# A change to a kernel

A Trainium2 kernel in raw Bass. Each change is traced through the code before it is run; then its result is given, and at the end why.

## The inputs

From the reference program:

~~~python
kernel_name = 'mk_sandwich_d1_jaxref_r8_333c8b'
~~~

The reference program's inputs, by name, type and shape:

~~~text
L0_attn_hidden_states: float32 [2, 1024, 512]
L0_attn_Wq: float32 [512, 4096]
L0_attn_Wk: float32 [512, 1024]
L0_attn_Wv: float32 [512, 1024]
L0_attn_Wo: float32 [4096, 512]
L0_ffn_w1: float32 [1376, 512]
L0_ffn_w2: float32 [1376, 512]
L0_ffn_w3: float32 [512, 1376]
~~~

## The kernel

This version passes the check below. Parts that the changes do not touch are left out, as marked.

~~~python
from contextlib import ExitStack
import numpy as np
import concourse.bass as bass
from concourse import mybir
F32 = mybir.dt.float32
F16 = mybir.dt.float16
BF16 = mybir.dt.bfloat16
ALU = mybir.AluOpType
ACT = mybir.ActivationFunctionType
AX = mybir.AxisListType
P = 128
HID = 512
NC = HID // P
HEADS, KVH = 32, 8
GRP = HEADS // KVH
BATCH, SEQ, WIN = 2, 1024, 64
TILES = BATCH * SEQ // P
TPB = SEQ // P
STEP = 4
TURNS = KVH * TILES
STEPS = TURNS // STEP
# ... lines 22 to 24 left out
QW = GRP * P
KVW = 2 * P
WW = QW + KVW + HID
WSCALE = 256.0
HSCALE = 16.0
ATT_SCALE = float(P) ** -0.5
EPS = 1e-5
# ... lines 32 to 34 left out
NF4_PIECE = 512
NF4_REST = NF4_COLS - STEPS * NF4_PIECE
# ... lines 37 to 43 left out
class Tile:
    def __init__(self, i, p):
        self.i, self.p = i, p
    def real(self):
        return not isinstance(self.i, int) or 0 <= STEP * self.i + self.p < TURNS
# ... lines 49 to 53 left out
def wait_tile(eng, sem, t, back=0):
    v = t.count() - back
    if isinstance(v, int) and v <= 0:
        return
    eng.wait_ge(sem, v)
def turns(eng, last_lag, turn):
    for p in range(STEP):
        turn(Tile(0, p))
    with eng.Fori(1, STEPS) as i:
        for p in range(STEP):
# ... lines 64 to 112 stand in the diff
    wq_v = wq.rearrange("(c p) (k n) -> c k p n", p=P, n=QW)
    wk_v = wk.rearrange("(c p) (k n) -> c k p n", p=P, n=P)
    wv_v = wv.rearrange("(c p) (k n) -> c k p n", p=P, n=P)
    wo_v = wo.rearrange("(k c p) n -> c k p n", p=P, c=GRP)
    wf_v = wf.rearrange("(p n) -> p n", p=P)
    dq_v = dq.rearrange("(p n) -> p n", p=P)
    wf_p = wf_v[:, 0:STEPS * NF4_PIECE].rearrange("p (i n) -> p i n", n=NF4_PIECE)
    dq_p = dq_v[:, 0:STEPS * NF4_PIECE].rearrange("p (i n) -> p i n", n=NF4_PIECE)
    with ExitStack() as whole:
        def sbw(name, shape, dt):
            return whole.enter_context(nc.sbuf_tensor(name, shape, dt))
        def sem(name):
            return whole.enter_context(nc.semaphore(name))
        xh = sbw("xh", [P, NC, TILES, P], F16)
        xl = sbw("xl", [P, NC, TILES, P], F16)
        rows = sbw("rows", [P, TILES, HID], F32)
        ident = sbw("ident", [P, P], F32)
        bank = [whole.enter_context(nc.psum_tensor(f"bank{j}", [P, 512], F32)) for j in range(8)]
        st = sbw("st", [P, TILES, 6], F32)
# ... lines 132 to 159 stand in the diff
        identb = sb("identb", [P, P], BF16)
        cau = sb("cau", [P, 512])
        cum = sb("cum", [P, 130])
        keep = sb("keep", [P, 2])
        raw_qkv = sb("raw_qkv", [P, QW + KVW])
        raw_o = sb("raw_o", [P, HID])
        wh = sb("wh", [P, 8, WW], F16)
        wl = sb("wl", [P, 8, WW], F16)
# ... lines 168 to 185 left out
        krT = sb("krT", [P, 4, WIN])
# ... lines 187 to 203 left out
        f_raw = sb("f_raw", [P, NF4_PIECE])
        f_abs = sb("f_abs", [P, NF4_PIECE])
        f_nrm = sb("f_nrm", [P, NF4_PIECE])
        f_max = sb("f_max", [P, 2, NF4_PIECE // BLK])
        f_safe = sb("f_safe", [P, NF4_PIECE // BLK])
        f_rec = sb("f_rec", [P, NF4_PIECE // BLK])
        f_s = sb("f_s", [P, 8, NF4_PIECE])
        f_acc = sb("f_acc", [P, NF4_PIECE])
        f_dq = sb("f_dq", [P, NF4_PIECE])
        PQ, PKV, X0, X1, SC, SM, PO, PW = bank
        names = """q_done kv_done small_done qrT_done at_done sc_done pt_done u_done qsT_done ktT_done o_done
            wo_done v_ev ke_ev e1_ev l1_ev q_exp dec_ev krT_ev qrT_ev p_exp ktT_ev oT_ev
# ... lines 216 to 221 stand in the diff
        def part_of(job, part):
            lo, hi = part_columns[part]
# ... lines 224 to 236 stand in the diff
                sp.dma_start(raw_qkv[:, 0:QW], wq_v[c, k]).then_inc(s["raw_a"], 16)
                sp.dma_start(raw_qkv[:, QW:QW + P], wk_v[c, k]).then_inc(s["raw_a"], 16)
                sp.dma_start(raw_qkv[:, QW + P:], wv_v[c, k]).then_inc(s["raw_a"], 16)
                if not (isinstance(job, int) and job == 0):
                    sp.wait_ge(s["wo_lo"], job)
                sp.dma_start(raw_o[:], wo_v[c, k]).then_inc(s["raw_b"], 16)
            def load_piece(i, n):
                if not (isinstance(i, int) and i == 0):
                    sp.wait_ge(s["f_nrmd"], n)
                sp.dma_start(f_raw[:], wf_p[:, i, :]).then_inc(s["f_in"], 16)
            def store_piece(i):
# ... lines 248 to 258 stand in the diff
                load_piece(c + 1, c + 1)
                if c:
                    store_piece(c - 1)
            with sp.Fori(1, KVH) as k:
                for c in range(NC):
                    load_weights(c, (k + 1) % KVH, k * NC + (NC + c))
                    load_piece((k * NC + (c + 1)) % STEPS, k * NC + (c + 1))
                    store_piece(k * NC + (c - 1))
            store_piece(STEPS - 1)
            sp.wait_ge(s["f_out"], 16 * STEPS)
# ... lines 269 to 275 stand in the diff
                wait_tile(pool, s["qrope_d"], t)
                nc.gpsimd.tensor_tensor(qc[:, r, :], qc[:, r, :], qs[:, r, :], ALU.add).then_inc(s["qrope_p"], 1)
            def rotate_k(t):
                r = t.p % 2
                wait_tile(pool, s["krope_d"], t)
                nc.gpsimd.tensor_tensor(kc[:, r, :], kc[:, r, :], ks[:, r, :], ALU.add).then_inc(s["krope_p"], 1)
            def softmax_q(t):
                r = t.p % 2
                wait_tile(pool, s["rq_d"], t)
                v = qe[:, r, :].rearrange("p (h n) -> p h n", h=GRP)
                nc.gpsimd.tensor_tensor(v, v, rq[:, r, :].unsqueeze(2).to_broadcast([P, GRP, P]),
                                        ALU.mult).then_inc(s["qn_p"], 1)
            def softmax_p(t):
# ... lines 289 to 291 left out
                nc.gpsimd.tensor_tensor(v, v, rp[:, r, :].unsqueeze(2).to_broadcast([P, GRP, P]),
                                        ALU.mult).then_inc(s["pn_p"], 1)
            def split_low(job, part):
                src, lo, hi, _, high, low, n = part_of(job, part)
                pool.wait_ge(high, n)
                nc.gpsimd.tensor_tensor(wl[:, job % 8, lo:hi], src, wh[:, job % 8, lo:hi], ALU.subtract).then_inc(low, 1)
            def nf4_add(t):
                for k in NF4_STEPS[t.p]:
                    pool.wait_ge(s["f_sd"], t.i * 15 + (k + 1))
                    if k == 1:
                        if not (isinstance(t.i, int) and t.i == 0):
                            pool.wait_ge(s["f_dqd"], t.i)
                        nc.gpsimd.tensor_tensor(f_acc[:], f_s[:, 0, :], f_s[:, 1, :], ALU.add).then_inc(s["f_ad"], 1)
                    elif k > 1:
                        pool.wait_ge(s["f_ad"], t.i * 14 + (k - 1))
                        nc.gpsimd.tensor_tensor(f_acc[:], f_acc[:], f_s[:, k % 8, :], ALU.add).then_inc(s["f_ad"], 1)
# ... lines 308 to 313 stand in the diff
                    rotate_q(l1)
                if t.real():
                    rotate_k(t)
                if l1.real():
                    softmax_q(l1)
                    nf4_add(l1)
                    softmax_p(l1)
                if t.real():
                    split_low(t.i + NC, t.p)
            turns(pool, 1, turn)
        @block.scalar
        def _(act):
            def k_exps(t):
# ... lines 327 to 337 left out
                nc.scalar.activation(kabs[:, r, :], PKV[:, 0:P], ACT.Abs, scale=1.0 / WSCALE).then_inc(s["kabs_ev"], 1)
# ... lines 339 to 342 left out
            def q_exps(t):
# ... lines 344 to 346 left out
                for h in range(GRP):
                    last = nc.scalar.activation(qe[:, r, h * P:(h + 1) * P], PQ[:, h * P:(h + 1) * P], ACT.Exp,
                                                bias=nqm[:, r, h:h + 1], scale=1.0 / WSCALE,
# ... lines 350 to 367 left out
            def p_exps(t):
# ... lines 369 to 371 left out
                for j in range(GRP):
                    last = nc.scalar.activation(pr[:, r, j * P:(j + 1) * P], SC[:, j * P:(j + 1) * P], ACT.Exp,
                                                bias=npm[:, r, j:j + 1], scale=ATT_SCALE,
# ... lines 375 to 388 left out
            def split_high(i, job, part):
                src, lo, hi, scaled, high, _, n = part_of(job, part)
                if part == 0:
                    act.wait_ge(s["raw_a"], (job + 1) * 48)
                if part == 3:
                    act.wait_ge(s["raw_b"], (job + 1) * 16)
                nc.scalar.activation(src, src, ACT.Copy, scale=WSCALE).then_inc(scaled, 1)
                if not (isinstance(i, int) and i <= 0):
                    act.wait_ge(s["q_done"] if part < 3 else s["wo_done"], i * STEP)
                act.wait_ge(scaled, n)
                nc.scalar.activation(wh[:, job % 8, lo:hi], src, ACT.Copy).then_inc(high, 1)
            def copy_o(t):
                wait_tile(act, s["o_done"], t)
                wait_tile(act, s["wo_done"], t, 2)
                nc.scalar.activation(oT[:, t.p % 2].rearrange("p h b n -> p b h n"),
                                     PO[:].rearrange("p (b h n) -> p b h n", b=2, h=GRP), ACT.Copy)\
                    .then_inc(s["oT_ev"], 1)
            def turn(t):
# ... lines 407 to 411 left out
                    decays(l1)
                if t.real():
                    k_exps(t)
                    nf4_abs(t)
                if l1.real():
                    copy_qrT(l1)
                    p_exps(l1)
                if t.real():
# ... lines 420 to 438 stand in the diff
                s4 = src.rearrange("p (h a n) -> p h a n", h=n, a=2)
                d4 = ds.rearrange("p (h a n) -> p h a n", h=n, a=2)
                nc.vector.tensor_tensor(dc.rearrange("p (h n) -> p h n", n=P // 2),
                                        src.rearrange("p (h n) -> p h n", n=P // 2), cos_b(t, 2 * n), ALU.mult)
                nc.vector.tensor_tensor(d4[:, :, 0, :], s4[:, :, 1, :], sin_b(t, 0, n), ALU.mult)
                nc.vector.tensor_tensor(d4[:, :, 1, :], s4[:, :, 0, :], sin_b(t, 1, n), ALU.mult).then_inc(done, 1)
            def use_k(t):
                r = t.p % 2
                wait_tile(dve, s["kv_done"], t)
                nc.vector.tensor_reduce(kmx[:, r, :], PKV[:, 0:P], AX.X, ALU.max).then_inc(s["kmx_d"], 1)
                nc.vector.tensor_scalar(kneg[:, r, :], PKV[:, 0:P], 0.0, 1.0 / WSCALE, ALU.min, ALU.mult)\
                    .then_inc(s["kneg_d"], 1)
                wait_tile(dve, s["kmx_d"], t)
                nc.vector.tensor_scalar(nkm[:, r, :], kmx[:, r, :], -1.0 / WSCALE, None, ALU.mult).then_inc(s["nkm_d"], 1)
                wait_tile(dve, s["small_done"], t, 2)
                rope(t, PKV[:, 0:P], 1, kc[:, r, :], ks[:, r, :], s["krope_d"])
            def log_decay(t):
# ... lines 456 to 458 left out
                nc.vector.tensor_tensor(kneg[:, r, :], kneg[:, r, :], kabs[:, r, :], ALU.subtract).then_inc(s["g_d"], 1)
# ... lines 460 to 498 left out
            def p_sums(t):
# ... lines 500 to 502 left out
                nc.vector.reciprocal(rp[:, r, :], psm[:, r, :]).then_inc(s["rp_d"], 1)
            def mask_gla(t):
                wait_tile(dve, s["at_done"], t)
                wait_tile(dve, s["pa_d"], t, 1)
                nc.vector.tensor_tensor(am[:], X1[:], cau[:], ALU.mult).then_inc(s["am_d"], 1)
            def add_gla(t):
# ... lines 509 to 511 left out
                nc.vector.tensor_tensor(pa[:, t.p % 2, :], X1[:], am[:], ALU.add).then_inc(s["pa_d"], 1)
            def state(t):
                r, nxt = t.p % 2, t.back(-1)
                wait_tile(dve, s["u_done"], t)
                nc.vector.tensor_tensor(su[:], SM[:, 0:P], sr[:, r, :], ALU.add).then_inc(s["su_d"], 1)
                if not nxt.real():
                    return
                wait_tile(dve, s["dec_ev"], nxt)
                scale = edT[:, 1 - r, P:P + 1]
                if nxt.p == 0:
                    nc.vector.tensor_tensor(em[:, 0, :], scale, keep[:, nxt.i % 2:nxt.i % 2 + 1] if isinstance(nxt.i, int)
                                            else keep[:].unsqueeze(2)[:, nxt.i % 2, :], ALU.mult).then_inc(s["em_d"], 1)
                    dve.wait_ge(s["em_d"], nxt.i)
                    scale = em[:, 0, :]
                wait_tile(dve, s["su_d"], t)
# ... lines 527 to 532 stand in the diff
            def nf4(t):
                i = t.i
                if t.p == 0:
                    dve.wait_ge(s["f_in"], i * 16 + 16)
                    raw3 = f_raw[:].rearrange("p (b n) -> p b n", n=BLK)
                    dve.wait_ge(s["f_absd"], i + 1)
                    fmax = f_max[:, i % 2, :]
                    nc.vector.tensor_reduce(fmax, f_abs[:].rearrange("p (b n) -> p b n", n=BLK), AX.X, ALU.max)\
                        .then_inc(s["f_maxd"], 1)
                    dve.wait_ge(s["f_maxd"], i + 1)
                    nc.vector.scalar_tensor_tensor(out=f_safe[:], in0=fmax, scalar=0.0, in1=fmax,
                                                   op0=ALU.is_equal, op1=ALU.add).then_inc(s["f_safed"], 1)
                    dve.wait_ge(s["f_safed"], i + 1)
                    nc.vector.reciprocal(f_rec[:], f_safe[:]).then_inc(s["f_recd"], 1)
# ... lines 547 to 597 left out
            def nf4_rest():
                n = NF4_REST
                b = n // BLK
                blocks = lambda a: a[:, 0:n].rearrange("p (b n) -> p b n", n=BLK)
                spread = lambda a: a[:, 0:b].unsqueeze(2).to_broadcast([P, b, BLK])
                done = 0
                def then(ins):
                    nonlocal done
                    done += 1
                    ins.then_inc(s["f_rest"], 1)
                    dve.wait_ge(s["f_rest"], done)
                dve.wait_ge(s["f_rin"], 16)
                then(nc.vector.scalar_tensor_tensor(out=f_abs[:, 0:n], in0=f_dq[:, 0:n], scalar=-1.0, in1=f_dq[:, 0:n],
                                                    op0=ALU.mult, op1=ALU.max))
                then(nc.vector.tensor_reduce(f_max[:, 1, 0:b], blocks(f_abs), AX.X, ALU.max))
                then(nc.vector.scalar_tensor_tensor(out=f_safe[:, 0:b], in0=f_max[:, 1, 0:b], scalar=0.0,
                                                    in1=f_max[:, 1, 0:b], op0=ALU.is_equal, op1=ALU.add))
                then(nc.vector.reciprocal(f_rec[:, 0:b], f_safe[:, 0:b]))
                then(nc.vector.tensor_tensor(blocks(f_nrm), blocks(f_dq), spread(f_rec), ALU.mult))
                then(nc.vector.tensor_scalar(f_acc[:, 0:n], f_nrm[:, 0:n], float(BOUND[0]), float(DELTA[0]),
                                             ALU.is_gt, ALU.mult))
                for k in range(1, 15):
                    then(nc.vector.tensor_scalar(f_abs[:, 0:n], f_nrm[:, 0:n], float(BOUND[k]), float(DELTA[k]),
                                                 ALU.is_gt, ALU.mult))
# ... lines 622 to 633 stand in the diff
                wait_tile(pe, s["g_d"], t)
                wait_tile(pe, s["krope_p"], t)
                wait_tile(pe, s["ktT_ev"], t, 1)
                nc.tensor.matmul(SM[:, 0:P], cum[:, 0:P], kneg[:, r, :], start=True, stop=True)
                nc.tensor.matmul(SM[:, P:P + 130], kneg[:, r, :], cum[:], start=True, stop=True)
                nc.tensor.transpose(SM[:, 260:260 + P], kc[:, r, :], ident[:]).then_inc(s["small_done"], 1)
            def turn_q(t):
                r = t.p % 2
                wait_tile(pe, s["qrope_p"], t)
                wait_tile(pe, s["qt_d"], t, 1)
                for h in range(GRP):
                    last = nc.tensor.transpose(X0[:, h * P:(h + 1) * P], qc[:, r, h * P:(h + 1) * P], ident[:])
                last.then_inc(s["qrT_done"], 1)
# ... lines 647 to 653 left out
            def project_out(t):
                if t.p == 0:
                    pe.wait_ge(s["wo_lo"], t.i + NC)
# ... lines 657 to 659 left out
                for h in range(GRP):
                    for k, w in enumerate((wh, wl)):
                        last = nc.tensor.matmul(PW[:], oT[:, t.p % 2, h].rearrange("p b n -> p (b n)"),
# ... lines 663 to 665 left out
            def project(t, dst, lo, hi, done):
                sl = slot(t)
                n = 0
                for c in range(NC):
                    for a, w in ((xh, wh), (xh, wl), (xl, wh)):
                        av = a[:].rearrange("p c (g q) n -> p c g q n", q=STEP)[:, c, t_index(t), t.p, :]
                        last = nc.tensor.matmul(dst, av, w[:, sl + c, lo:hi], start=(n == 0), stop=(n == 3 * NC - 1))
# ... lines 673 to 682 left out
            def scores(t):
# ... lines 684 to 688 left out
                low = 1 - r
                for b in range(2):
                    high = 2 + r if b else 3 - r
                    keys = krT[:, low:high + 1:high - low, :]
                    for hp in range(2):
                        j = 2 * b + hp
                        last = nc.tensor.matmul(SC[:, j * P:(j + 1) * P],
# ... lines 696 to 698 left out
            def probabilities(t):
# ... lines 700 to 702 left out
                for j in range(GRP):
                    last = nc.tensor.transpose(X1[:, j * P:(j + 1) * P], pr[:, r, j * P:(j + 1) * P], ident[:])
# ... lines 705 to 713 left out
            def qsT_and_ktT(t):
# ... lines 715 to 717 left out
                for h in range(GRP):
                    last = nc.tensor.transpose(X0[:, h * P:(h + 1) * P], qe[:, r, h * P:(h + 1) * P], ident[:])
# ... lines 720 to 723 left out
            def output(t):
# ... lines 725 to 727 left out
                for b, v in enumerate((vm, va)):
                    last = nc.tensor.matmul(PO[:, b * 256:(b + 1) * 256], v[:, t.p, :], pa[:, r, b * 256:(b + 1) * 256],
# ... lines 730 to 755 left out
def ffn(nc, sem, bank, rows, xh, xl, ident, stats, x_rows, out_rows, dq):
    with ExitStack() as ctx:
        def sb(name, shape, dt=F32):
            return ctx.enter_context(nc.sbuf_tensor(name, shape, dt))
# ... lines 760 to 764 left out
        xn = sb("xn3", [P, STEP, HID])
        wt = sb("wt", [P, 4, HID])
        norms = {"att": stats, "new": [sb("new_st", [P, TILES, 6]), sb("new_mv", [P, TILES, 2]),
                                       sb("new_sd", [P, TILES]), sb("new_rs", [P, TILES])]}
# ... lines 769 to 781 left out
        x_in = [sem(f"res_in{j}") for j in range(2 * STEP)]
# ... lines 783 to 791 left out
        before = [("w12", j) for j in (0, shared, shared + 1)] + [("x", t) for t in range(STEP)]
        later = TILES // STEP - 1
# ... lines 794 to 824 left out
        with nc.Block() as block:
# ... lines 826 to 837 left out
            def _(sp):
                def load_x(t):
                    if t >= 2 * STEP:
                        sp.wait_ge(r["x1"], t - 2 * STEP + 1)
                    sp.dma_start(xr[:, t % (2 * STEP), :], x_rows[:, t, :]).then_inc(x_in[t % (2 * STEP)], 16)
                def load_weights(n):
                    kind, j = jobs[n]
                    if n >= 4:
                        sp.wait_ge(r["turned"], place[jobs[n - 4]] + 1)
                    if kind == "w12":
                        m = min(P, 2 * FFN - j * P)
                        sp.dma_start(wt[0:m, n % 4, :], w12_v[j * P:j * P + m, :]).then_inc(w_in[n % 4], 16)
                    else:
                        m = width(j)
                        sp.dma_start(wt[:, n % 4, 0:m * HID // P].rearrange("p (j n) -> p j n", n=m),
                                     w3_v[:, :, j * P:j * P + m]).then_inc(w_in[n % 4], 16)
                for n in range(3):
                    load_weights(n)
                for t in range(STEP):
                    load_x(t)
                load_weights(3)
                for t in range(STEP, 2 * STEP):
                    load_x(t)
                for n in range(4, len(jobs)):
                    load_weights(n)
                    if n in (5, 8):
                        for t in range(2 * STEP, 3 * STEP) if n == 5 else range(3 * STEP, TILES):
                            load_x(t)
                def group(g):
                    for q in range(STEP):
                        after(sp, f["oa"] if q % 2 else f["o"], STEP // 2, g, q // 2 + 1)
                        out4 = out_rows.rearrange("p (g q) n -> p g q n", q=STEP)
                        sp.dma_start(out4[:, g, q, :], yo[:, q, :]).then_inc(f_out[q], 16)
                groups(sp, group)
                for q in range(STEP):
                    sp.wait_ge(f_out[q], 16 * (TILES // STEP))
            @block.tensor
            def _(pe):
                def turn(item):
# ... lines 877 to 884 left out
                    src, dst, _, _ = shown(item)
                    for c in range(NC):
                        rows_in = src[c].shape[0]
                        last = nc.tensor.transpose(dst[:, c, :], src[c], ident[0:rows_in, 0:rows_in])
                    last.then_inc(r["turned"], 1)
                def hidden(g, c):
                    n = width(c)
                    todo = within[c] if first(g) else []
                    for dst, off, free, done in ((G, 0, "sg", "gate"), (U, FFN, "hf", "up")):
# ... lines 894 to 899 left out
                        for d in range(NC):
                            for a, ww in ((xh, w12h), (xl, w12h), (xh, w12l)):
                                x4 = a[:].rearrange("p c (g q) n -> p c g (q n)", q=STEP)[:, d, g, :]
                                last = nc.tensor.matmul(dst[0:n, :], ww[:, d, off + c * P:off + c * P + n], x4,
# ... lines 904 to 910 left out
                def down(g, c):
# ... lines 912 to 918 left out
                    for q in range(STEP):
                        for k, (a, ww) in enumerate(((hh, w3h), (hh, w3l), (hl, w3h))):
                            last = nc.tensor.matmul(Y[q][:], a[0:n, c % 2, q * P:(q + 1) * P], ww[0:n, c, :],
# ... lines 922 to 935 left out
            def _(act):
                def high(item):
                    act.wait_ge(r["turned"], place[item] + 1)
                    _, src, hi, _ = shown(item)
                    nc.scalar.activation(hi, src, ACT.Copy, scale=1.0 if item[0] == "x" else WSCALE)\
                        .then_inc(r["high"], 1)
                def deviation(kind, lo, hi):
                    sd = norms[kind][2][:, lo * STEP:hi * STEP]
                    act.wait_ge(r[kind + "_var"], hi)
                    nc.scalar.activation(sd, sd, ACT.Sqrt).then_inc(r[kind + "_sd"], 1)
                def normalise(kind, tiles):
                    act.wait_ge(r[kind + "_shift"], 2 if tiles[0] >= STEP else 1)
                    for t in tiles:
                        if kind == "new" and t >= STEP:
                            act.wait_ge(r["turned"], place[("x", t - STEP)] + 1)
                        nc.scalar.activation(xn[:, t % STEP, :] if kind == "new" else rows[:, t, :], rows[:, t, :],
                                             ACT.Identity, scale=norms[kind][3][:, t:t + 1],
                                             bias=shift[kind][:, t:t + 1]).then_inc(r["xn" if kind == "new" else "z"], 1)
                def group(g):
                    for c in range(FC):
# ... lines 956 to 967 left out
                        if first(g) and c >= TURN_FROM:
                            if c == TURN_FROM:
                                deviation("new", 1, later + 1)
                            if c < TURN_FROM + 2 * later:
                                normalise("new", tiles_of(c))
                        after(act, f["hf"], FC, g, c + 1)
                        after(act, f["y"], FC, g, c - 1)
                        nc.scalar.activation(hh[0:n, c % 2, :], hf[0:n, c % 2, :], ACT.Copy).then_inc(f["hh"], 1)
                    after(act, f["var"], 1, g, 1)
                    nc.scalar.activation(ysd[:, :], ysd[:, :], ACT.Sqrt).then_inc(f["sd"], 1)
                    after(act, f["shift"], 1, g, 1)
                    for q in range(1, STEP, 2):
                        after(act, f_out[q], 16, g, 0)
                        nc.scalar.activation(yo[:, q, :], Y[q][:], ACT.Identity, scale=yrs[:, q:q + 1],
                                             bias=ysh[:, q:q + 1]).then_inc(f["za"], 1)
                deviation("att", 0, 1)
                normalise("att", range(STEP))
                for item in before[0:3]:
# ... lines 986 to 994 stand in the diff
                def low(item):
                    dve.wait_ge(r["high"], place[item] + 1)
                    _, src, hi, lo = shown(item)
                    if item[0] == "x":
                        nc.vector.tensor_tensor(lo, src, hi, ALU.subtract).then_inc(r["low"], 1)
                    else:
                        nc.vector.scalar_tensor_tensor(out=lo, in0=src, scalar=WSCALE, in1=hi,
                                                       op0=ALU.mult, op1=ALU.subtract).then_inc(r["low"], 1)
                def statistics(kind, g):
                    st, mv, sd, _ = norms[kind]
                    ts = range(g * STEP, (g + 1) * STEP)
                    for t in ts:
                        if kind == "new":
                            dve.wait_ge(r["x1"], t + 1)
                        nc.vector.bn_stats(st[:, t, :], rows[:, t, :]).then_inc(r[kind + "_st"], 1)
                    for t in ts:
                        dve.wait_ge(r[kind + "_st"], t + 1)
                        nc.vector.bn_aggr(mv[:, t, :], st[:, t, :]).then_inc(r[kind + "_mv"], 1)
                    dve.wait_ge(r[kind + "_mv"], (g + 1) * STEP)
                    eps = EPS * WSCALE * WSCALE if kind == "att" else EPS
                    nc.vector.tensor_scalar(sd[:, g * STEP:(g + 1) * STEP], mv[:, g * STEP:(g + 1) * STEP, 1], eps, None,
                                            ALU.add).then_inc(r[kind + "_var"], 1)
                def scales(kind, lo, hi):
                    _, mv, sd, rs = norms[kind]
                    ts = slice(lo * STEP, hi * STEP)
                    n = 2 if lo else 1
                    dve.wait_ge(r[kind + "_sd"], n)
                    nc.vector.reciprocal(rs[:, ts], sd[:, ts]).then_inc(r[kind + "_rs"], 1)
                    dve.wait_ge(r[kind + "_rs"], n)
                    nc.vector.scalar_tensor_tensor(out=shift[kind][:, ts], in0=mv[:, ts, 0], scalar=-1.0, in1=rs[:, ts],
                                                   op0=ALU.mult, op1=ALU.mult).then_inc(r[kind + "_shift"], 1)
                def group(g):
# ... lines 1027 to 1041 left out
                    for q in range(STEP):
# ... lines 1043 to 1046 left out
                        nc.vector.bn_stats(yst[:, q, :], Y[q][:]).then_inc(f["st"], 1)
                    after(dve, f["st"], STEP, g, STEP)
                    nc.vector.memset(ysd[:, :], 0.0)
                    for q in range(STEP):
                        nc.vector.bn_aggr(ymv[:, q, :], yst[:, q, :]).then_inc(f["mv"], 1)
                    after(dve, f["mv"], STEP, g, STEP)
                    nc.vector.tensor_scalar(ysd[:, :], ymv[:, :, 1], EPS * (WSCALE * HSCALE) ** 2, None, ALU.add)\
                        .then_inc(f["var"], 1)
                    after(dve, f["sd"], 1, g, 1)
                    after(dve, f["za"], STEP // 2, g, 0)
                    nc.vector.reciprocal(yrs[:, :], ysd[:, :]).then_inc(f["rs"], 1)
                    after(dve, f["rs"], 1, g, 1)
                    nc.vector.scalar_tensor_tensor(out=ysh[:, :], in0=ymv[:, :, 0], scalar=-1.0, in1=yrs[:, :],
                                                   op0=ALU.mult, op1=ALU.mult).then_inc(f["shift"], 1)
                    for n, q in enumerate(range(0, STEP, 2)):
                        after(dve, f_out[q], 16, g, 0)
                        nc.vector.tensor_scalar(yo[:, q, :], Y[q][:], ymv[:, q, 0:1], yrs[:, q:q + 1],
                                                ALU.subtract, ALU.mult).then_inc(f["z"], 1)
                    for n, q in enumerate(range(0, STEP, 2)):
                        after(dve, f["z"], STEP // 2, g, n + 1)
# ... lines 1067 to 1082 stand in the diff
                def residual(g):
                    for t in range(g * STEP, (g + 1) * STEP):
                        pool.wait_ge(x_in[t % (2 * STEP)], 16 * (t // (2 * STEP) + 1))
                        pool.wait_ge(r["z"], t + 1)
                        nc.gpsimd.tensor_tensor(rows[:, t, :], rows[:, t, :], xr[:, t % (2 * STEP), :], ALU.add)\
                            .then_inc(r["x1"], 1)
                def group(g):
                    for c in range(FC):
                        n = width(c)
                        after(pool, f["hh"], FC, g, c + 1)
                        after(pool, f["y"], FC, g, c - 1)
                        nc.gpsimd.tensor_tensor(hl[0:n, c % 2, :], hf[0:n, c % 2, :], hh[0:n, c % 2, :], ALU.subtract)\
                            .then_inc(f["hl"], 1)
                        if first(g) and c < later:
                            residual(c + 1)
                    for n, q in enumerate(range(1, STEP, 2)):
                        after(pool, f["za"], STEP // 2, g, n + 1)
                        nc.gpsimd.tensor_tensor(yo[:, q, :], yo[:, q, :], rows_of(g, q), ALU.add).then_inc(f["oa"], 1)
                residual(0)
                groups(pool, group)
def constants():
# ... lines 1104 to 1107 left out
    cos = lay(np.cos(fr).astype(np.float32) / np.float32(WSCALE))
    sn = lay(np.sin(fr).astype(np.float32) / np.float32(WSCALE))
    sin = np.ascontiguousarray(np.stack([-sn, sn], axis=3))
    a = np.arange(P)[:, None] % WIN
    slot = np.arange(P)[None, :]
    win = np.zeros((P, 2, 2, 2, P), np.float32)
# ... lines 1114 to 1121 left out
    win = np.ascontiguousarray(win.reshape(P, 2, 512))
    j = np.arange(P)[:, None]
    i = np.arange(P)[None, :]
    cau = (j <= i).astype(np.float32).reshape(P, 2, 1, WIN)
    cau = np.ascontiguousarray(np.broadcast_to(cau, (P, 2, GRP, WIN)).reshape(P, 512))
    mid = P // 2 - 1
    cum = np.zeros((P, 130), np.float32)
# ... lines 1129 to 1131 left out
    keep = np.ones((P, 2), np.float32)
# ... lines 1133 to 1135 left out
def kernel(L0_attn_hidden_states, L0_attn_Wq, L0_attn_Wk, L0_attn_Wv, L0_attn_Wo, L0_ffn_w1, L0_ffn_w2, L0_ffn_w3):
# ... lines 1137 to 1146 left out
    dq = nc.dram_tensor("dequantised", (3 * FFN * HID,), F32, kind="Internal").ap()
# ... lines 1148 to 1150 left out
~~~

## The check

Each version is built for the chip and then run in the instruction-level simulator with its race detector on. The run must end, and the outputs must be finite and agree with the reference within bounds. A version can fail by a data race, a semaphore race, a deadlock, NaN or inf, wrong values, a read of memory that it has not written, or a refusal by the build. The simulator fills memory that was never written with NaN and refuses most reads of bytes that still belong to an earlier tile.

## Change 1, to the kernel above

~~~diff
--- before.py
+++ after.py
@@ -64,49 +64,6 @@
             turn(Tile(i, p))
     for p in range(last_lag):
         turn(Tile(STEPS, p))
-def norm_tiles(block, nc, src, stats, xn, xh, xl, ident, tp, s, ready):
-    st, mv, sd, rs = stats
-    s_st, s_mv, s_var, s_sd, s_rs, s_xn, s_tp, s_hi, s_lo = s
-    @block.vector
-    def _(dve):
-        for t in range(TILES):
-            dve.wait_ge(*ready(t))
-            nc.vector.bn_stats(st[:, t, :], src[:, t, :]).then_inc(s_st, 1)
-        for t in range(TILES):
-            dve.wait_ge(s_st, t + 1)
-            nc.vector.bn_aggr(mv[:, t, :], st[:, t, :]).then_inc(s_mv, 1)
-        dve.wait_ge(s_mv, TILES)
-        nc.vector.tensor_scalar(sd[:, :], mv[:, :, 1], EPS, None, ALU.add).then_inc(s_var, 1)
-        dve.wait_ge(s_sd, 1)
-        nc.vector.reciprocal(rs[:, :], sd[:, :]).then_inc(s_rs, 1)
-        dve.wait_ge(s_rs, 1)
-        for t in range(TILES + 1):
-            if t < TILES:
-                if t >= 2:
-                    dve.wait_ge(s_tp, t - 1)
-                nc.vector.tensor_scalar(xn[:, t % 2, :], src[:, t, :], mv[:, t, 0:1], rs[:, t:t + 1],
-                                        ALU.subtract, ALU.mult).then_inc(s_xn, 1)
-            if t >= 1:
-                dve.wait_ge(s_hi, t)
-                nc.vector.tensor_tensor(xl[:, :, t - 1, :], tp[(t - 1) % 2][:].rearrange("p (c n) -> p c n", c=NC),
-                                        xh[:, :, t - 1, :], ALU.subtract).then_inc(s_lo, 1)
-    @block.tensor
-    def _(pe):
-        for t in range(TILES):
-            pe.wait_ge(s_xn, t + 1)
-            if t >= 2:
-                pe.wait_ge(s_lo, t - 1)
-            for c in range(NC):
-                last = nc.tensor.transpose(tp[t % 2][:, c * P:(c + 1) * P], xn[:, t % 2, c * P:(c + 1) * P], ident[:])
-            last.then_inc(s_tp, 1)
-    @block.scalar
-    def _(act):
-        act.wait_ge(s_var, 1)
-        nc.scalar.activation(sd[:, :], sd[:, :], ACT.Sqrt).then_inc(s_sd, 1)
-        for t in range(TILES):
-            act.wait_ge(s_tp, t + 1)
-            nc.scalar.activation(xh[:, :, t, :], tp[t % 2][:].rearrange("p (c n) -> p c n", c=NC),
-                                 ACT.Copy).then_inc(s_hi, 1)
 def layer(nc, x, wq, wk, wv, wo, wf, cosc, sinc, winmask, causal, cumsum, identc, keepc, dq, out):
     x_rows = x.rearrange("b (t p) d -> p (b t) d", p=P)
     out_rows = out.rearrange("b (t p) d -> p (b t) d", p=P)
@@ -132,28 +89,16 @@
         mv = sbw("mv", [P, TILES, 2], F32)
         sd = sbw("sd", [P, TILES], F32)
         rs = sbw("rs", [P, TILES], F32)
-        with ExitStack() as ctx:
-            xn = ctx.enter_context(nc.sbuf_tensor("xn", [P, 2, HID], F32))
-            x_in = [sem(f"x_in{j}") for j in range(TILES // STEP)]
-            id_in = sem("id_in")
-            s1 = [sem("ln1_" + n) for n in ("st", "mv", "var", "sd", "rs", "xn", "tp", "hi", "lo")]
-            block = ctx.enter_context(nc.Block())
-            @block.sync
-            def _(sp):
-                sp.dma_start(ident[:], identc).then_inc(id_in, 16)
-                for j in range(TILES // STEP):
-                    g = slice(j * STEP, (j + 1) * STEP)
-                    sp.dma_start(rows[:, g, :], x_rows[:, g, :]).then_inc(x_in[j], 16)
-                sp.wait_ge(id_in, 16)
-            norm_tiles(block, nc, rows, (st, mv, sd, rs), xn, xh, xl, ident, bank, s1, lambda t: (x_in[t // STEP], 16))
-        attention(nc, whole, sem, bank, rows, xh, xl, ident, wq_v, wk_v, wv_v, wo_v, wf_v, wf_p, dq_v, dq_p,
-                  cosc, sinc, winmask, causal, cumsum, keepc)
+        attention(nc, sem, bank, rows, xh, xl, ident, (st, mv, sd, rs), x_rows, wq_v, wk_v, wv_v, wo_v, wf_v, wf_p,
+                  dq_v, dq_p, cosc, sinc, winmask, causal, cumsum, identc, keepc)
         ffn(nc, sem, bank, rows, xh, xl, ident, (st, mv, sd, rs), x_rows, out_rows, dq)
-def attention(nc, whole, sem, bank, acc, xh, xl, ident, wq_v, wk_v, wv_v, wo_v, wf_v, wf_p, dq_v, dq_p,
-              cosc, sinc, winmask, causal, cumsum, keepc):
+def attention(nc, sem, bank, rows, xh, xl, ident, stats, x_rows, wq_v, wk_v, wv_v, wo_v, wf_v, wf_p, dq_v, dq_p,
+              cosc, sinc, winmask, causal, cumsum, identc, keepc):
     with ExitStack() as ctx:
         def sb(name, shape, dt=F32):
             return ctx.enter_context(nc.sbuf_tensor(name, shape, dt))
+        xn = sb("xn", [P, STEP, HID])
+        xshift = sb("xshift", [P, TILES])
         cos = sb("cos", [P, 2, STEP, P // 2])
         sin = sb("sin", [P, 2, STEP, 2, P // 2])
         win = sb("win", [P, 2, 512], BF16)
@@ -216,6 +161,7 @@
             kmx_d nkm_d kabs_ev kneg_d krope_d g_d rks_d kt_d qmx_d nqm_d qrope_d rq_d qt_d pmx_d npm_d
             rp_d am_d pa_d su_d em_d sr_d acc_d qrope_p krope_p qn_p pn_p
             wqk_sc wqk_hi wqk_lo wo_sc wo_hi wo_lo raw_a raw_b consts z_id
+            x_st x_mv x_var x_sd x_rs x_shift x_norm x_turned x_hi x_lo zeroed id_in
             f_in f_absd f_maxd f_safed f_recd f_nrmd f_sd f_ad f_dqd f_out f_rin f_rest f_rout""".split()
         s = {n: sem("s_" + n) for n in names}
         part_columns = ((0, 256), (256, 512), (512, 768), (QW + KVW, WW))
@@ -224,13 +170,16 @@
             src = raw_qkv[:, lo:hi] if part < 3 else raw_o[:]
             kind, n = ("wqk", job * 3 + (part + 1)) if part < 3 else ("wo", job + 1)
             return src, lo, hi, s[kind + "_sc"], s[kind + "_hi"], s[kind + "_lo"], n
+        x_in = [sem(f"x_in{g}") for g in range(TILES // STEP)]
+        x_bank = bank[0:2]
+        acc = rows
         t_index = lambda t: t.i % (TILES // STEP)
         block = ctx.enter_context(nc.Block())
         @block.sync
         def _(sp):
-            for dst, src in ((cos[:], cosc), (sin[:], sinc), (f_s[:, 0:2, :], winmask), (cau[:], causal), (cum[:], cumsum),
-                             (keep[:], keepc)):
-                sp.dma_start(dst, src).then_inc(s["consts"], 16)
+            def load_x(g):
+                ts = slice(g * STEP, (g + 1) * STEP)
+                sp.dma_start(rows[:, ts, :], x_rows[:, ts, :]).then_inc(x_in[g], 16)
             def load_weights(c, k, job):
                 if not (isinstance(job, int) and job == 0):
                     sp.wait_ge(s["wqk_lo"], job * 3)
@@ -248,11 +197,20 @@
                 sp.wait_ge(s["f_dqd"], i + 1)
                 sp.dma_start(dq_p[:, i, :], f_dq[:]).then_inc(s["f_out"], 16)
             sp.dma_start(f_dq[:, 0:NF4_REST], wf_v[:, STEPS * NF4_PIECE:]).then_inc(s["f_rin"], 16)
+            load_x(0)
+            sp.dma_start(ident[:], identc).then_inc(s["id_in"], 16)
+            load_x(1)
             load_weights(0, 0, 0)
+            for g in range(2, TILES // STEP):
+                load_x(g)
+            load_weights(1, 0, 1)
+            for dst, src in ((cos[:], cosc), (sin[:], sinc), (f_s[:, 0:2, :], winmask), (cau[:], causal), (cum[:], cumsum),
+                             (keep[:], keepc)):
+                sp.dma_start(dst, src).then_inc(s["consts"], 16)
+            for job in range(2, NC):
+                load_weights(job, 0, job)
             sp.wait_ge(s["f_rest"], 5 + 29 + 1)
             sp.dma_start(dq_v[:, STEPS * NF4_PIECE:], f_dq[:, 0:NF4_REST]).then_inc(s["f_rout"], 16)
-            for c in range(1, NC):
-                load_weights(c, 0, c)
             load_piece(0, 0)
             for c in range(NC):
                 load_weights(c, 1, NC + c)
@@ -269,7 +227,6 @@
             sp.wait_ge(s["f_rout"], 16)
         @block.gpsimd
         def _(pool):
-            nc.gpsimd.memset(acc[:], 0.0).then_inc(s["z_id"], 1)
             nc.gpsimd.memset(vm[:], 0.0).then_inc(s["z_id"], 1)
             def rotate_q(t):
                 r = t.p % 2
@@ -308,6 +265,8 @@
             for job in range(NC):
                 for part in range(4):
                     split_low(job, part)
+            pool.wait_ge(s["x_norm"], TILES)
+            nc.gpsimd.memset(acc[:], 0.0).then_inc(s["zeroed"], 1)
             def turn(t):
                 l1 = t.back(1)
                 if l1.real():
@@ -420,19 +379,33 @@
                     split_high(t.i, t.i + NC, t.p)
                 if l1.real():
                     copy_ktT(l1)
-            for job in range(NC):
+            _, _, sd, rs = stats
+            def x_deviation(g):
+                ts = slice(g * STEP, (g + 1) * STEP)
+                act.wait_ge(s["x_var"], g + 1)
+                nc.scalar.activation(sd[:, ts], sd[:, ts], ACT.Sqrt).then_inc(s["x_sd"], 1)
+            x_deviation(0)
+            for g in range(TILES // STEP):
+                ts = range(g * STEP, (g + 1) * STEP)
+                act.wait_ge(s["x_shift"], g + 1)
+                for t in ts:
+                    if t >= STEP:
+                        act.wait_ge(s["x_turned"], t - STEP + 1)
+                    nc.scalar.activation(xn[:, t % STEP, :], rows[:, t, :], ACT.Identity, scale=rs[:, t:t + 1],
+                                         bias=xshift[:, t:t + 1]).then_inc(s["x_norm"], 1)
+                if g + 1 < TILES // STEP:
+                    x_deviation(g + 1)
+                for t in ts:
+                    act.wait_ge(s["x_turned"], t + 1)
+                    nc.scalar.activation(xh[:, :, t, :], x_bank[t % 2][:].rearrange("p (c n) -> p c n", c=NC),
+                                         ACT.Copy).then_inc(s["x_hi"], 1)
                 for part in range(4):
-                    split_high(-1, job, part)
+                    split_high(-1, g, part)
             act.preload_act_table_set("natural_log_exp_and_others")
             turns(act, 3, turn)
         @block.vector
         def _(dve):
             nc.vector.memset(sr[:], 0.0).then_inc(s["sr_d"], 1)
-            dve.wait_ge(s["consts"], 96)
-            nc.vector.tensor_copy(identb[:], ident[:]).then_inc(s["z_id"], 1)
-            nc.vector.tensor_copy(win[:], f_s[:, 0:2, :]).then_inc(s["z_id"], 1)
-            nc.vector.memset(krT[:], 0.0).then_inc(s["z_id"], 1)
-            dve.wait_ge(s["z_id"], 5)
             cos_b = lambda t, n: cos[:, t.i % 2, t.p, :].unsqueeze(1).to_broadcast([P, n, P // 2])
             sin_b = lambda t, half, n: sin[:, t.i % 2, t.p, half, :].unsqueeze(1).to_broadcast([P, n, P // 2])
             def rope(t, src, n, dc, ds, done):
@@ -527,6 +500,8 @@
                 nc.vector.tensor_scalar(sr[:, 1 - r, :], su[:], edT[:, r, P - 1:P], scale, ALU.mult, ALU.mult)\
                     .then_inc(s["sr_d"], 1)
             def add_out(t):
+                if isinstance(t.i, int) and t.i == 0 and t.p == 0:
+                    dve.wait_ge(s["zeroed"], 1)
                 wait_tile(dve, s["wo_done"], t)
                 a = acc[:].rearrange("p (g q) n -> p g q n", q=STEP)[:, t_index(t), t.p, :]
                 nc.vector.tensor_tensor(a, PW[:], a, ALU.add).then_inc(s["acc_d"], 1)
@@ -622,12 +597,59 @@
                     then(nc.vector.tensor_tensor(f_acc[:, 0:n], f_acc[:, 0:n], f_abs[:, 0:n], ALU.add))
                 then(nc.vector.scalar_tensor_tensor(out=blocks(f_dq), in0=blocks(f_acc), scalar=float(CODE[0]),
                                                     in1=spread(f_max[:, 1]), op0=ALU.add, op1=ALU.mult))
+            def x_statistics(g):
+                st, mv, sd, _ = stats
+                ts = range(g * STEP, (g + 1) * STEP)
+                dve.wait_ge(x_in[g], 16)
+                for t in ts:
+                    nc.vector.bn_stats(st[:, t, :], rows[:, t, :]).then_inc(s["x_st"], 1)
+                for t in ts:
+                    dve.wait_ge(s["x_st"], t + 1)
+                    nc.vector.bn_aggr(mv[:, t, :], st[:, t, :]).then_inc(s["x_mv"], 1)
+                dve.wait_ge(s["x_mv"], (g + 1) * STEP)
+                ts = slice(g * STEP, (g + 1) * STEP)
+                nc.vector.tensor_scalar(sd[:, ts], mv[:, ts, 1], EPS, None, ALU.add).then_inc(s["x_var"], 1)
+            def x_scales(g):
+                _, mv, sd, rs = stats
+                ts = slice(g * STEP, (g + 1) * STEP)
+                dve.wait_ge(s["x_sd"], g + 1)
+                nc.vector.reciprocal(rs[:, ts], sd[:, ts]).then_inc(s["x_rs"], 1)
+                dve.wait_ge(s["x_rs"], g + 1)
+                nc.vector.scalar_tensor_tensor(out=xshift[:, ts], in0=mv[:, ts, 0], scalar=-1.0, in1=rs[:, ts],
+                                               op0=ALU.mult, op1=ALU.mult).then_inc(s["x_shift"], 1)
+            def x_low(g):
+                for t in range(g * STEP, (g + 1) * STEP):
+                    dve.wait_ge(s["x_hi"], t + 1)
+                    nc.vector.tensor_tensor(xl[:, :, t, :], x_bank[t % 2][:].rearrange("p (c n) -> p c n", c=NC),
+                                            xh[:, :, t, :], ALU.subtract).then_inc(s["x_lo"], 1)
             nf4_rest()
+            x_statistics(0)
+            x_scales(0)
+            for g in range(TILES // STEP):
+                if g + 1 < TILES // STEP:
+                    x_statistics(g + 1)
+                    x_scales(g + 1)
+                x_low(g)
+            dve.wait_ge(s["consts"], 96)
+            nc.vector.tensor_copy(identb[:], ident[:]).then_inc(s["z_id"], 1)
+            nc.vector.tensor_copy(win[:], f_s[:, 0:2, :]).then_inc(s["z_id"], 1)
+            nc.vector.memset(krT[:], 0.0).then_inc(s["z_id"], 1)
+            dve.wait_ge(s["z_id"], 4)
             turns(dve, 3, turn)
         @block.tensor
         def _(pe):
+            pe.wait_ge(s["id_in"], 16)
+            for t in range(TILES):
+                pe.wait_ge(s["x_norm"], t + 1)
+                if t >= 2:
+                    pe.wait_ge(s["x_lo"], t - 1)
+                for c in range(NC):
+                    last = nc.tensor.transpose(x_bank[t % 2][:, c * P:(c + 1) * P], xn[:, t % STEP, c * P:(c + 1) * P],
+                                               ident[:])
+                last.then_inc(s["x_turned"], 1)
+            pe.wait_ge(s["x_lo"], TILES)
             pe.wait_ge(s["consts"], 96)
-            pe.wait_ge(s["z_id"], 5)
+            pe.wait_ge(s["z_id"], 4)
             slot = lambda t: (t.i // NC) % 2 * NC
             def decays_and_krT(t):
                 r = t.p % 2
@@ -986,9 +1008,9 @@
                     high(item)
                 deviation("new", 0, 1)
                 normalise("new", range(STEP))
-                deviation("att", 1, later + 1)
                 for item in before[3:]:
                     high(item)
+                deviation("att", 1, later + 1)
                 groups(act, group)
             @block.vector
             def _(dve):
@@ -1067,16 +1089,16 @@
                         nc.vector.tensor_tensor(yo[:, q, :], yo[:, q, :], rows_of(g, q), ALU.add).then_inc(f["o"], 1)
                 statistics("att", 0)
                 scales("att", 0, 1)
-                for g in range(1, later + 1):
-                    statistics("att", g)
-                    if g == 1:
-                        for item in before[0:3]:
-                            low(item)
-                        statistics("new", 0)
-                        scales("new", 0, 1)
-                scales("att", 1, later + 1)
+                for item in before[0:3]:
+                    low(item)
+                statistics("new", 0)
+                scales("new", 0, 1)
+                statistics("att", 1)
                 for item in before[3:]:
                     low(item)
+                for g in range(2, later + 1):
+                    statistics("att", g)
+                scales("att", 1, later + 1)
                 groups(dve, group)
             @block.gpsimd
             def _(pool):
~~~

### Trace

1. The diff, hunk by hunk.
   - `norm_tiles` is removed, with its DVE, PE and ACT streams.
   - `layer` loses the first block: `xn` [P,2,HID], four `x_in`, `id_in` and nine `ln1_` semaphores. `attention` now takes `stats`, `x_rows` and `identc`.
   - `attention` gains `xn` [P,4,512] F32, `xshift` [P,16], twelve named semaphores, four `x_in`, `x_bank = bank[0:2]` and `acc = rows`.
   - SP: x, ident, weights and constants are reordered, and the `f_rest` wait moves behind job 3.
   - Pool: the memset of `acc` moves behind `x_norm` and signals `zeroed`.
   - ACT: x normalise and high copies are interleaved with `split_high`.
   - DVE: `nf4_rest`, then x statistics, scales and lows, then the constants. `z_id` falls from 5 to 4, and `add_out` waits on `zeroed`.
   - - PE: the transposes of the sixteen x tiles precede the constants wait.
   - `ffn`: ACT moves `deviation("att", 1, ...)`; DVE reorders statistics and lows.

2. Capacity. `xn` takes 4*512*4 = 8192 bytes and `xshift` 64 bytes per partition, now alive with the attention buffers; the old 4096-byte `xn` was released before them. Printed long-lived tensors are `xh` and `xl` (16 KiB each) and `rows` (32 KiB); `wh` and `wl` add 20 KiB each. Many allocations are left out, so no total can be formed; this stays a residual risk. Semaphores go from 14 removed to 16 added, two more net.

3. Does the start of SP lock up? Job 0 waits for nothing. Job 1 waits `wqk_lo >= 3` and `wo_lo >= 1`, which come from Pool after ACT's `split_high(-1, 0, part)`, itself after x group 0. Group 0 needs `load_x(0)`, `ident` and `f_rin`, all issued before job 1. Groups 2 and 3 are also issued before it. Job 2 needs `wqk_lo >= 6` and job 3 needs 9, which need ACT groups 1 and 2; neither needs anything SP issues later. The `f_rest` wait for 35 is met by `nf4_rest`, which needs only `f_rin`. SP does not close a cycle.

4. Do ACT, DVE and PE lock up?
   - First trip: DVE raises `x_var` to 1; ACT takes the root, `x_sd` = 1; DVE gives `x_shift` = 1. DVE then does `x_statistics(1)` and waits `x_sd >= 2`. ACT normalises tiles 0 to 3 with no `x_turned` wait and runs `x_deviation(1)` before any high copy, so `x_sd` reaches 2.
   - PE turns tiles 0 and 1; tile 2 waits `x_lo >= 1`. DVE reaches `x_low(0)` after `x_scales(1)`, and ACT supplies `x_hi` = 1 from `x_turned` = 1.
   - Middle, g=1: ACT's normalise of tile 4 waits `x_turned >= 1`, already 4. `x_deviation(2)` waits `x_var >= 3`; DVE reaches it after `x_low(0)`, for which ACT has already issued four highs.
   - Last, g=3: neither engine asks for group 4. Tile 15 waits `x_turned >= 12` on ACT and `x_lo >= 14` on PE. All are reachable.

5. Can an `xn` slot or a bank be overwritten early? Tile t writes `xn[:, t % STEP]` after `x_turned >= t-3`, which is completion of tile t-4. PE writes `x_bank[t % 2]` after `x_lo >= t-1`, completion of DVE's read of tile t-2. ACT's read of that bank is older, since `x_hi` preceded that DVE read. The two readers of one bank are kept apart by `x_hi`; the PSUM page's collision rule is respected for readers as well as writers. Afterwards PE waits `x_lo >= 16` before banks 0 and 1 become `PQ` and `PKV`. The transposes do not form an accumulation group.

6. Are the statistics ordered on one engine? The Trainium skill's VectorE page says the DRAIN does not make same-engine read-after-write safe. Here `bn_aggr` waits `x_st >= t+1`, the variance waits `x_mv >= 4g+4`, and the shift waits `x_rs >= g+1`. ACT reads `rs` and `xshift` after `x_shift >= g+1`, which covers both. `sd` slices of different groups are disjoint. The ACT operands, [P,1] scale and bias with Identity, are legal SBUF pointers.

7. `rows` is both x and accumulator. Can the memset wipe live x? Pool waits `x_norm >= 16`, so all ACT reads are finished. ACT had waited `x_shift >= 4`, behind all `bn_stats`, behind each `x_in[g] >= 16`. Reads and DMA writes therefore precede the memset.

8. Does every add to `acc` follow the memset? The new wait fires only for an integer `t.i == 0` and `t.p == 0`. `turns(dve, 3, turn)` runs the prologue with `Tile(0, 0..3)`; a lag of at most 3 reaches tile (0,0) by p=3, where `i` is still a Python integer. Later adds sit behind that wait on the DVE queue. Pool signals `zeroed` before its own turns and depends on no turn, so this closes.

9. The constants. Six DMAs make `consts` 96, the only printed waited value. `winmask` lands in `f_s[:, 0:2]`; `nf4_rest` uses `f_abs`, `f_acc`, `f_nrm`, not `f_s`. `z_id` increments are `vm`, `identb`, `win`, `krT`, four in all, matching both waits. A `z_id` wait in left-out lines cannot be judged. `identb` reads `ident`, ordered through `id_in`, `x_turned`, `x_hi` and DVE's wait on it. The DMA page's shared-semaphore hazard does not touch x, as each load has its own semaphore, and `consts` is awaited at its total.

10. Does losing the block barrier expose other buffers? PE's first projection follows `x_lo >= 16`, so `xh` and `xl` are complete. `f_raw` piece 0 is issued after `f_rest >= 35`, so ACT's `f_abs` write cannot meet `nf4_rest`. The `f_rout` store still precedes `load_piece(0, 0)`, so its place relative to later `f_dq` writes is kept; the lines guarding that write are left out. The removed `id_in` wait on SP is replaced by PE's.

11. `ffn` ordering. ACT now does all the `before` highs, then waits `att_var >= 4`. DVE does the first three lows, new group 0, att group 1, the remaining lows, att groups 2 and 3, then waits `att_sd >= 2`. Remaining lows need highs that ACT issues before its wait, and `new_sd` = 1 comes before those highs. No cycle forms. Tiles from 4 onward are overwritten only after `att_shift >= 2`, behind all att statistics. The order of items in `high` and `low` is unchanged, so `place` still matches.

12. Weighing. The riskiest new access is Pool's memset of `rows`; `pool.wait_ge(s["x_norm"], TILES)` and the `zeroed` wait in `add_out` close it. The remaining doubts are SBUF growth of about 8 KiB and left-out waits. The forecast is a pass.

Verdict before the run: it passes the check (chance of passing: 85 in 100).

### Result

The version passed the check.

## Why change 1 passed

A near version deadlocked:

~~~text
DeadlockException: Deadlock detected!
simulate(): machine quiescent with 48 timeline(s) still parked — deadlock:
  core 0 I-1288: parked on SemWait { wait: SyncWait { sync_type: semaphore, id: 162, ant_name: Some("s_x_sd"), wait_mode: sem_ge_imm, wait_value: Some(2), wait_reg: None }, receive_overhead_ns: 7 }
  core 0 I-2067: parked on SemWait { wait: SyncWait { sync_type: semaphore, id: 168, ant_name: Some("s_x_lo"), wait_mode: sem_ge_imm, wait_value: Some(1), wait_reg: None }, receive_overhead_ns: 29 }
[cut]
~~~

From that version to this one (the hunks that bear on the fault; 3 others are left out):

~~~diff
--- before.py
+++ after.py
@@ -379,20 +381,25 @@
                     copy_ktT(l1)
             _, _, sd, rs = stats
-            for g in range(TILES // STEP):
+            def x_deviation(g):
                 ts = slice(g * STEP, (g + 1) * STEP)
                 act.wait_ge(s["x_var"], g + 1)
                 nc.scalar.activation(sd[:, ts], sd[:, ts], ACT.Sqrt).then_inc(s["x_sd"], 1)
-                for part in range(4):
-                    split_high(-1, g, part)
+            x_deviation(0)
+            for g in range(TILES // STEP):
+                ts = range(g * STEP, (g + 1) * STEP)
                 act.wait_ge(s["x_shift"], g + 1)
-                for t in range(g * STEP, (g + 1) * STEP):
+                for t in ts:
                     if t >= STEP:
                         act.wait_ge(s["x_turned"], t - STEP + 1)
                     nc.scalar.activation(xn[:, t % STEP, :], rows[:, t, :], ACT.Identity, scale=rs[:, t:t + 1],
                                          bias=xshift[:, t:t + 1]).then_inc(s["x_norm"], 1)
-                for t in range(g * STEP, (g + 1) * STEP):
+                if g + 1 < TILES // STEP:
+                    x_deviation(g + 1)
+                for t in ts:
                     act.wait_ge(s["x_turned"], t + 1)
                     nc.scalar.activation(xh[:, :, t, :], x_bank[t % 2][:].rearrange("p (c n) -> p c n", c=NC),
                                          ACT.Copy).then_inc(s["x_hi"], 1)
+                for part in range(4):
+                    split_high(-1, g, part)
             act.preload_act_table_set("natural_log_exp_and_others")
             turns(act, 3, turn)
@@ -603,4 +610,7 @@
                 ts = slice(g * STEP, (g + 1) * STEP)
                 nc.vector.tensor_scalar(sd[:, ts], mv[:, ts, 1], EPS, None, ALU.add).then_inc(s["x_var"], 1)
+            def x_scales(g):
+                _, mv, sd, rs = stats
+                ts = slice(g * STEP, (g + 1) * STEP)
                 dve.wait_ge(s["x_sd"], g + 1)
                 nc.vector.reciprocal(rs[:, ts], sd[:, ts]).then_inc(s["x_rs"], 1)
@@ -613,11 +623,12 @@
                     nc.vector.tensor_tensor(xl[:, :, t, :], x_bank[t % 2][:].rearrange("p (c n) -> p c n", c=NC),
                                             xh[:, :, t, :], ALU.subtract).then_inc(s["x_lo"], 1)
+            nf4_rest()
+            x_statistics(0)
+            x_scales(0)
             for g in range(TILES // STEP):
-                x_statistics(g)
-                if g == 0:
-                    nf4_rest()
-                if g >= 1:
-                    x_low(g - 1)
-            x_low(TILES // STEP - 1)
+                if g + 1 < TILES // STEP:
+                    x_statistics(g + 1)
+                    x_scales(g + 1)
+                x_low(g)
             dve.wait_ge(s["consts"], 96)
             nc.vector.tensor_copy(identb[:], ident[:]).then_inc(s["z_id"], 1)
~~~

The change could most easily have broken in the loop through ACT, DVE and PE at group 0. DVE runs `x_statistics(1)` and `x_scales(1)` before `x_low(0)`, so it waits for `x_sd` 2 while `x_lo` is still 0. PE turns tiles 0 and 1, then waits for `x_lo` 1 before tile 2. ACT must therefore take the second root without needing tile 2. The line that does this is `x_deviation(g + 1)`, placed before the copies that wait `act.wait_ge(s["x_turned"], t + 1)`. It asks only for `x_var` 2, which DVE raises before its own wait.

The near version took the root at the head of ACT's next trip, after all four high copies of group 0. The copy of tile 2 needs `x_turned` 3, PE needs `x_lo` 1, and DVE needs `x_sd` 2: a cycle. Its message prints two of these waits, I-1288 on `s_x_sd` with value 2 and I-2067 on `s_x_lo` with value 1. ACT's wait on `x_turned` is likely among the cut lines.

The deciding rule comes from the code: each engine meets its waits in program order, and a wait opens only when its increments arrive. The near run shows the cycle and this run shows it gone; neither was run on a chip.

The trace in hindsight. Step 4 decided it: it placed `x_deviation(1)` "before any high copy", which is what the near version lacked. Step 3 is false in one place: "Group 0 needs `load_x(0)`, `ident` and `f_rin`". ACT's group 0 also runs `x_deviation(1)`, which waits `x_var` 2 and so needs `load_x(1)`; its `split_high` needs job 0's weights too. Both are issued before job 1's waits, so the conclusion stands. The pass settles the SBUF doubt of step 2 and, for the simulator, the left-out waits of steps 9 and 10. Step 8 relied on the lag of `add_out`, whose call is left out.

To carry over. When a prologue is pipelined across engines with one group of statistics running ahead, walk the first group in each engine's program order, and check that the producer of the next group's value issues it before any wait that depends on the consumer's later work.
